# A change to a kernel

A Trainium2 kernel in Tile. Each change is traced through the code before it is run; then its result is given, and at the end why.

## The inputs

From the reference program:

~~~python
kernel_name = 'mk_gnn_ffn_d2_gnn_r8_2027c5'
~~~

The reference program's inputs, by name, type and shape:

~~~text
x: float32 [1250, 512]
src: int32 [41250]
dst: int32 [41250]
L0_gnn_wc: float32 [512, 512]
L0_gnn_wn: float32 [512, 512]
L0_gnn_bias: float32 [512]
L0_ffn_ln_g: float32 [512]
L0_ffn_ln_b: float32 [512]
L0_ffn_Wq: float32 [512, 512]
L0_ffn_Wk: float32 [512, 512]
L0_ffn_Wv: float32 [512, 512]
L0_ffn_Wo: float32 [512, 512]
L0_ffn_qn_g: float32 [64]
L0_ffn_kn_g: float32 [64]
L0_ffn_gate_W: float32 [512, 8]
L0_ffn_gate_b: float32 [8]
L0_ffn_W1: float32 [8, 512, 256]
L0_ffn_b1: float32 [8, 256]
L0_ffn_W2: float32 [8, 256, 512]
L0_ffn_b2: float32 [8, 512]
L1_gnn_W_self: float32 [512, 512]
L1_gnn_W_neigh: float32 [512, 512]
L1_gnn_bias: float32 [512]
L1_gnn_gamma: float32 [512]
L1_gnn_beta: float32 [512]
L1_ffn_pos_w: float32 [512, 1, 3]
L1_ffn_pos_b: float32 [512]
L1_ffn_qkv_w: float32 [1536, 512]
L1_ffn_qkv_b: float32 [1536]
L1_ffn_wo_w: float32 [512, 512]
L1_ffn_wo_b: float32 [512]
~~~

## The kernel

This version passes the check below.

~~~python
from contextlib import ExitStack
import concourse.bass as bass
import concourse.tile as tile
from concourse import bass_isa, mybir
from concourse._compat import with_exitstack
from concourse.bass import ds
from concourse.masks import make_identity
F32 = mybir.dt.float32
F16 = mybir.dt.float16
U16 = mybir.dt.uint16
I32 = mybir.dt.int32
AF = mybir.ActivationFunctionType
ALU = mybir.AluOpType
AX = mybir.AxisListType
N = 1250
P = 125
T = N // P
D = 512
K = D // 128
H = 8
DH = D // H
E = 8
FF = 256
NE = 41250
NCK = NE // P
GC = 10
G = NCK // GC
TOPK = 16
CHUNKS = ((0, 4), (4, 8), (8, 10))
EPS = 1e-5
LOWEST = -3.0e38
@with_exitstack
def tile_gnn_ffn_d2(ctx: ExitStack, tc: tile.TileContext, a: dict, out: bass.AP):
    nc = tc.nc
    PSUM = bass.MemoryType.PSUM
    const = ctx.enter_context(tc.tile_pool(name="const", bufs=1))
    keep = ctx.enter_context(tc.tile_pool(name="keep", bufs=1))
    wpool = ctx.enter_context(tc.tile_pool(name="wpool", bufs=3))
    work = ctx.enter_context(tc.tile_pool(name="work", bufs=2))
    def span(t0, t1):
        return slice(t0 * P, t1 * P)
    def load_w(w, name):
        t = wpool.tile([128, K, D], F32, tag="w", name=name)
        nc.sync.dma_start(t, w.rearrange("(k p) f -> p k f", p=128))
        return t
    def load_expert(e):
        t = wpool.tile([128, 2 * K * FF], F32, tag="w", name=f"we{e}")
        w1 = t[:, : K * FF].rearrange("p (k f) -> p k f", k=K)
        w2 = t[:, K * FF :].rearrange("p (f d) -> p f d", f=FF // 128)
        nc.sync.dma_start(w1, a["W1"][e].rearrange("(k p) f -> p k f", p=128))
        nc.sync.dma_start(w2, a["W2"][e].rearrange("(f p) d -> p f d", p=128))
        return w1, w2
    def row(v, name, n=D):
        t = const.tile([P, n], F32, name=name)
        nc.scalar.dma_start(t, bass.AP(tensor=v.tensor, offset=v.offset, ap=[[0, P], [1, n]]))
        return t
    def cols(v, name):
        t = const.tile(list(v.shape), F32, name=name)
        nc.scalar.dma_start(t, v)
        return t
    X = keep.tile([P, T, D], F32, name="X")
    ATu = keep.tile([P, T, N], U16, name="ATu")
    atf_pool = tc.tile_pool(name="atf", bufs=1)
    atf = atf_pool.__enter__()
    AT = atf.tile([P, T, N], F32, name="AT")
    with (
        tc.tile_pool(name="edges", bufs=1) as ix,
        tc.tile_pool(name="onehot", bufs=4) as oh,
        tc.tile_pool(name="ps_adj", bufs=2, space=PSUM) as ps_adj,
    ):
        dst_gi = ix.tile([G, GC * P], I32, name="dst_gi")
        dst_i = ix.tile([P, NCK], I32, name="dst_i")
        src_i = ix.tile([P, NCK], I32, name="src_i")
        nc.sync.dma_start(dst_gi, a["dst_g"])
        nc.scalar.dma_start(dst_i, a["dst_c"])
        nc.scalar.dma_start(src_i, a["src_c"])
        for h in range(2):
            s = slice(h * T // 2, (h + 1) * T // 2)
            nc.sync.dma_start(X[:, s, :], a["x"].rearrange("(t p) d -> p t d", p=P)[:, s, :])
        w_c = load_w(a["wc"], "w_c")
        w_n = load_w(a["wn"], "w_n")
        w_q = load_w(a["Wq"], "w_q")
        bias0 = row(a["bias0"], "bias0")
        ln_g = cols(a["ln_g"], "ln_g")
        ln_b = cols(a["ln_b"], "ln_b")
        qn_g = cols(a["qn_g"], "qn_g")
        kn_g = cols(a["kn_g"], "kn_g")
        gate_w = cols(a["gate_W"], "gate_w")
        gate_b = row(a["gate_b"], "gate_b", E)
        b1 = cols(a["b1"], "b1")
        b2 = cols(a["b2"], "b2")
        bias1 = row(a["bias1"], "bias1")
        gamma = row(a["gamma"], "gamma")
        beta1 = row(a["beta"], "beta1")
        pos_w = cols(a["pos_w"], "pos_w")
        pos_b = cols(a["pos_b"], "pos_b")
        qk_b = cols(a["qk_b"], "qk_b")
        v_b = row(a["v_b"], "v_b")
        wo_b = row(a["wo_b"], "wo_b")
        ident = const.tile([128, 128], F32, name="ident")
        make_identity(nc, ident)
        ones = const.tile([P, 1], F32, name="ones")
        nc.vector.memset(ones, 1.0)
        causal = const.tile([P, P], F32, name="causal")
        nc.gpsimd.memset(causal, 0.0)
        nc.gpsimd.affine_select(
            out=causal, in_=causal, compare_op=ALU.is_ge, fill=LOWEST, base=0,
            pattern=[[-1, P]], channel_multiplier=1,
        )
        ids = ix.tile([P, N], F16, name="ids")
        nc.gpsimd.iota(ids, pattern=[[1, N]], base=0, channel_multiplier=0,
                       allow_small_or_imprecise_dtypes=True)
        low = ix.tile([G, T], F32, name="low")
        nc.gpsimd.iota(low, pattern=[[P, T]], base=0, channel_multiplier=0,
                       allow_small_or_imprecise_dtypes=True)
        g_end = ix.tile([G, 1], F32, name="g_end")
        nc.gpsimd.iota(g_end, pattern=[[0, 1]], base=GC, channel_multiplier=GC,
                       allow_small_or_imprecise_dtypes=True)
        dst_gf = ix.tile([G, GC * P], F32, name="dst_gf")
        nc.vector.tensor_copy(dst_gf, dst_gi)
        d_min = ix.tile([G, 1], F32, name="d_min")
        d_max = ix.tile([G, 1], F32, name="d_max")
        nc.vector.tensor_reduce(d_min, dst_gf, AX.X, ALU.min)
        nc.vector.tensor_reduce(d_max, dst_gf, AX.X, ALU.max)
        dst_f = ix.tile([P, NCK], F32, name="dst_f")
        src_f = ix.tile([P, NCK], F32, name="src_f")
        nc.vector.tensor_copy(dst_f, dst_i)
        nc.vector.tensor_copy(src_f, src_i)
        live = ix.tile([G, T], F32, name="live")
        below = ix.tile([G, T], F32, name="below")
        nc.vector.tensor_scalar(live, low, d_max, None, op0=ALU.is_le)
        nc.vector.tensor_scalar(below, low, float(P), d_min, op0=ALU.add, op1=ALU.is_gt)
        nc.vector.tensor_mul(live, live, below)
        g_rest = ix.tile([G, 1], F32, name="g_rest")
        nc.vector.tensor_scalar(g_rest, g_end, -1.0, float(NCK + GC), op0=ALU.mult, op1=ALU.add)
        marks = ix.tile([G, 2, T], F32, name="marks")
        nc.vector.tensor_scalar(marks[:, 0, :], live, g_rest, None, op0=ALU.mult)
        nc.vector.tensor_scalar(marks[:, 1, :], live, g_end, None, op0=ALU.mult)
        tops = ix.tile([G, 2, T], F32, name="tops")
        nc.gpsimd.partition_all_reduce(tops, marks, G, bass_isa.ReduceOp.max)
        first = ix.tile([1, T], F32, name="first")
        nc.vector.tensor_scalar(first, tops[0:1, 0, :], -1.0, float(NCK), op0=ALU.mult, op1=ALU.add)
        limits = ix.tile([1, 2, T], I32, name="limits")
        nc.vector.tensor_tensor(limits[:, 0, :], first, tops[0:1, 1, :], ALU.min)
        nc.vector.tensor_copy(limits[:, 1, :], tops[0:1, 1, :])
        zero = ix.tile([P, 4 * P], F16, name="zero")
        nc.vector.memset(zero, 0.0)
        for m in range(T):
            begin = nc.values_load(limits[0:1, 0, m : m + 1], min_val=0, max_val=NCK - GC)
            end = nc.values_load(limits[0:1, 1, m : m + 1], min_val=0, max_val=NCK)
            acc = [ps_adj.tile([P, 512], F32, name=f"acc{j}") for j in range(3)]
            for j, (t0, t1) in enumerate(CHUNKS):
                n = (t1 - t0) * P
                nc.tensor.matmul(acc[j][:, :n], zero[:, :P], zero[:, :n], start=True, stop=False)
            with tc.For_i(begin, end, GC) as c_any:
                c0 = nc.s_assert_within(c_any, 0, NCK - GC)
                for c in range(GC):
                    d_hot = oh.tile([P, P], F16, name="d_hot")
                    s_hot = oh.tile([P, N], F16, name="s_hot")
                    nc.vector.tensor_scalar(d_hot, ids[:, span(m, m + 1)], dst_f[:, ds(c0 + c, 1)],
                                            None, op0=ALU.is_equal)
                    nc.vector.tensor_scalar(s_hot, ids, src_f[:, ds(c0 + c, 1)],
                                            None, op0=ALU.is_equal)
                    for j, (t0, t1) in enumerate(CHUNKS):
                        nc.tensor.matmul(acc[j][:, : (t1 - t0) * P], d_hot, s_hot[:, span(t0, t1)],
                                         start=False, stop=False)
            for j, (t0, t1) in enumerate(CHUNKS):
                n = (t1 - t0) * P
                nc.tensor.matmul(acc[j][:, :n], zero[:, :P], zero[:, :n], start=False, stop=True)
                nc.scalar.copy(AT[:, m, span(t0, t1)], acc[j][:, :n])
            nc.gpsimd.tensor_copy(ATu[:, m, :], AT[:, m, :])
    psum = ctx.enter_context(tc.tile_pool(name="psum", bufs=3, space=PSUM))
    def ps_mm():
        return psum.tile([128, 512], F32, tag="mm", name="ps_mm")
    def ps_tp():
        return psum.tile([128, 512], F32, tag="tp", name="ps_tp", bufs=2)
    def ps_o():
        return psum.tile([128, 512], F32, tag="o", name="ps_o", bufs=2)
    def ps_sm():
        return psum.tile([128, 512], F32, tag="sm", name="ps_sm", bufs=1)
    def norm(dest, x):
        st = work.tile([P, 6], F32, name="st")
        mv = work.tile([P, 2], F32, name="mv")
        rs = work.tile([P, 1], F32, name="rs")
        nc.vector.bn_stats(st, x)
        nc.vector.bn_aggr(mv, st)
        nc.vector.tensor_scalar(rs, mv[:, 1:2], EPS, None, op0=ALU.add)
        nc.vector.reciprocal(rs, rs)
        nc.scalar.sqrt(rs, rs)
        nc.vector.tensor_scalar(dest, x, mv[:, 0:1], rs, op0=ALU.subtract, op1=ALU.mult)
    def transposed(x):
        ps = ps_tp()
        for k in range(K):
            nc.tensor.transpose(ps[:, k * P : (k + 1) * P], x[:, k * 128 : (k + 1) * 128], ident[:P, :P])
        return ps[:, : K * P].rearrange("p (k n) -> p k n", k=K)
    def product(ps, xT, t, w):
        for k in range(K):
            nc.tensor.matmul(ps, xT[:, k, span(t, t + 1)], w[:, k, :], start=(k == 0), stop=(k == K - 1))
    with tc.tile_pool(name="g0", bufs=1) as g0:
        hT = g0.tile([128, K, N], F32, name="hT")
        nb = g0.tile([P, T, D], F32, name="nb")
        for t in range(T):
            h = work.tile([P, D], F32, name="h")
            norm(h, X[:, t, :])
            nc.gpsimd.tensor_add(X[:, t, :], X[:, t, :], bias0)
            nc.scalar.copy(hT[:, :, span(t, t + 1)], transposed(h))
            ps = ps_mm()
            product(ps[:P], hT, t, w_n)
            nc.scalar.copy(nb[:, t, :], ps[:P])
        for t in range(T):
            cnt = ps_sm()
            for d in range(T):
                nc.tensor.matmul(cnt[:P, :1], AT[:, d, span(t, t + 1)], ones, start=(d == 0), stop=(d == T - 1))
            rc = work.tile([P, 1], F32, name="rc")
            nc.vector.reciprocal(rc, cnt[:P, :1])
            own = ps_mm()
            product(own[:P], hT, t, w_c)
            agg = ps_o()
            for d in range(T):
                nc.tensor.matmul(agg[:P], AT[:, d, span(t, t + 1)], nb[:, d, :], start=(d == 0), stop=(d == T - 1))
            u = work.tile([P, D], F32, name="u")
            nc.vector.tensor_add(u, X[:, t, :], own[:P])
            nc.vector.scalar_tensor_tensor(X[:, t, :], agg[:P], rc, u, op0=ALU.mult, op1=ALU.add)
    atf_pool.__exit__(None, None, None)
    def attention_out(o, sums, t):
        r = work.tile([P, H], F32, name="r")
        nc.vector.reciprocal(r, sums)
        o_sb = work.tile([P, H, DH], F32, tag="heads", name="o_sb")
        nc.vector.tensor_mul(o_sb, o[:P].rearrange("p (h d) -> p h d", h=H),
                             r[:, :, None].to_broadcast([P, H, DH]))
        oT = work.tile([128, K, P], F32, tag="xT4", name="oT")
        nc.scalar.copy(oT, transposed(o_sb.rearrange("p h d -> p (h d)")))
        return oT
    def weighted_values(o, h, probs, V, n_tiles, ap):
        pT = ap.tile([P, T, P], F32, name="pT")
        for t0 in range(0, n_tiles, 4):
            t1 = min(t0 + 4, n_tiles)
            ps = ps_tp()
            for t in range(t0, t1):
                nc.tensor.transpose(ps[:P, span(t - t0, t - t0 + 1)], probs[:, span(t, t + 1)], ident[:P, :P])
            nc.scalar.copy(pT[:, t0:t1, :], ps[:P, : (t1 - t0) * P].rearrange("p (t n) -> p t n", n=P))
        for t in range(n_tiles):
            nc.tensor.matmul(o[:P, h * DH : (h + 1) * DH], pT[:, t, :], V[:, t, h * DH : (h + 1) * DH],
                             start=(t == 0), stop=(t == n_tiles - 1))
    def attend(scores, values, finish):
        steps = [(i, h) for i in range(T) for h in range(H)]
        made = {steps[0]: scores(*steps[0])}
        for n, (i, h) in enumerate(steps):
            if n + 1 < len(steps):
                made[steps[n + 1]] = scores(*steps[n + 1])
            values(i, h, made.pop((i, h)))
            if h == H - 1:
                finish(i)
    w_k = load_w(a["Wk"], "w_k")
    w_v = load_w(a["Wv"], "w_v")
    y_pool = tc.tile_pool(name="y0", bufs=1)
    y0 = y_pool.__enter__()
    yT = y0.tile([128, K, N], F32, name="yT")
    with tc.tile_pool(name="qkv0", bufs=1) as qkv0:
        qT = qkv0.tile([128, K, N], F32, name="qT")
        kT = qkv0.tile([128, K, N], F32, name="kT")
        V = qkv0.tile([P, T, D], F32, name="V")
        for t in range(T):
            h = work.tile([P, D], F32, name="h")
            norm(h, X[:, t, :])
            h2 = work.tile([P, D], F32, name="u")
            norm(h2, h)
            hT = work.tile([128, K, P], F32, tag="xT4", name="hT_t")
            ps = transposed(h2)
            for k in range(K):
                nc.scalar.activation(hT[:, k, :], ps[:, k, :], AF.Identity,
                                     bias=ln_b[:, k : k + 1], scale=ln_g[:, k : k + 1])
            for w, g, dest in ((w_q, qn_g, qT), (w_k, kn_g, kT)):
                ps = ps_mm()
                product(ps[:P], hT, 0, w)
                sq = work.tile([P, D], F32, name="sq")
                nc.scalar.square(sq, ps[:P])
                ss = work.tile([P, H], F32, name="ss")
                nc.vector.tensor_reduce(ss, sq.rearrange("p (h d) -> p h d", h=H), AX.X, ALU.add)
                nc.vector.tensor_scalar(ss, ss, 1e-12, None, op0=ALU.add)
                nc.vector.reciprocal(ss, ss)
                nc.scalar.sqrt(ss, ss)
                xn = work.tile([P, H, DH], F32, tag="heads", name="xn")
                nc.vector.tensor_mul(xn, ps[:P].rearrange("p (h d) -> p h d", h=H),
                                     ss[:, :, None].to_broadcast([P, H, DH]))
                nc.vector.tensor_scalar(dest[:, :, span(t, t + 1)], transposed(xn.rearrange("p h d -> p (h d)")),
                                        g, 1.0 if dest is qT else float(DH) ** 0.5, op0=ALU.mult, op1=ALU.mult)
            ps = ps_mm()
            product(ps[:P], hT, 0, w_v)
            nc.scalar.copy(V[:, t, :], ps[:P])
        w_o = load_w(a["Wo"], "w_o")
        experts = {0: load_expert(0), 1: load_expert(1)}
        with tc.tile_pool(name="att0", bufs=2) as at0:
            row_state = {}
            def scores0(i, h):
                if h == 0:
                    sums = work.tile([P, H], F32, name="sums")
                    row_state[i] = (ps_o(), sums)
                sums = row_state[i][1]
                j, b = h // 2, h % 2 * DH
                n = (i + 1) * P
                s = at0.tile([P, N], F32, name="s")
                for t0 in range(0, i + 1, 4):
                    t1 = min(t0 + 4, i + 1)
                    ps = ps_mm()
                    nc.tensor.matmul(ps[:P, : (t1 - t0) * P], qT[b : b + DH, j, span(i, i + 1)],
                                     kT[b : b + DH, j, span(t0, t1)], start=True, stop=True)
                    if t1 == i + 1:
                        if t1 - 1 > t0:
                            nc.scalar.copy(s[:, span(t0, i)], ps[:P, : (i - t0) * P])
                        nc.vector.tensor_add(s[:, span(i, i + 1)], ps[:P, span(i - t0, i - t0 + 1)], causal)
                    else:
                        nc.scalar.copy(s[:, span(t0, t1)], ps[:P, : (t1 - t0) * P])
                nm = at0.tile([P, 1], F32, name="nm")
                nc.vector.tensor_reduce(nm, s[:, :n], AX.X, ALU.max, negate=True)
                nc.scalar.activation(s[:, :n], s[:, :n], AF.Exp, bias=nm, accum_out=sums[:, h : h + 1])
                return s
            def values0(i, h, probs):
                weighted_values(row_state[i][0], h, probs, V, i + 1, at0)
            def finish0(i):
                oT = attention_out(*row_state.pop(i), i)
                ps = ps_sm()
                for f in range(K):
                    for k in range(K):
                        nc.tensor.matmul(ps[:, f * P : (f + 1) * P], w_o[:, k, f * 128 : (f + 1) * 128],
                                         oT[:, k, :], start=(k == 0), stop=(k == K - 1))
                nc.vector.tensor_copy(yT[:, :, span(i, i + 1)], ps[:, : K * P].rearrange("p (k n) -> p k n", k=K))
            attend(scores0, values0, finish0)
    with tc.tile_pool(name="moe", bufs=2) as moe:
        gate = moe.tile([P, T, E], F32, name="gate", bufs=1)
        for t in range(T):
            ps = ps_sm()
            for k in range(K):
                nc.tensor.matmul(ps[:P, :E], yT[:, k, span(t, t + 1)], gate_w[:, k, :],
                                 start=(k == 0), stop=(k == K - 1))
            g = moe.tile([P, E], F32, name="g")
            nc.vector.tensor_add(g, ps[:P, :E], gate_b)
            nm = moe.tile([P, 1], F32, name="nm")
            nc.vector.tensor_reduce(nm, g, AX.X, ALU.max, negate=True)
            total = moe.tile([P, 1], F32, name="total")
            nc.scalar.activation(g, g, AF.Exp, bias=nm, accum_out=total)
            nc.vector.reciprocal(total, total)
            nc.vector.tensor_scalar(gate[:, t, :], g, total, None, op0=ALU.mult)
            ps = ps_tp()
            nc.tensor.transpose(ps[:E, :P], gate[:, t, :], ident[:P, :P])
            gT = moe.tile([E, P], F32, name="gT")
            nc.vector.tensor_copy(gT, ps[:E, :P])
            ps = ps_o()
            nc.tensor.matmul(ps[:P], gT, b2, start=True, stop=True)
            nc.vector.tensor_add(X[:, t, :], X[:, t, :], ps[:P])
        for e in range(E):
            if e + 2 < E:
                experts[e + 2] = load_expert(e + 2)
            elif e + 2 == E:
                w_s = load_w(a["W_self"], "w_s")
            else:
                w_m = load_w(a["W_neigh"], "w_m")
            w1, w2 = experts.pop(e)
            hid = moe.tile([128, FF // 128, N], F32, name="hid")
            for f in range(FF // 128):
                for t0, t1 in CHUNKS:
                    n = (t1 - t0) * P
                    ps = ps_mm()
                    for k in range(K):
                        nc.tensor.matmul(ps[:, :n], w1[:, k, f * 128 : (f + 1) * 128], yT[:, k, span(t0, t1)],
                                         start=(k == 0), stop=(k == K - 1))
                    c = e * (FF // 128) + f
                    nc.scalar.activation(hid[:, f, span(t0, t1)], ps[:, :n], AF.Gelu_apprx_tanh,
                                         bias=b1[:, c : c + 1])
            for t in range(T):
                ps = ps_o()
                for f in range(FF // 128):
                    nc.tensor.matmul(ps[:P], hid[:, f, span(t, t + 1)], w2[:, f, :],
                                     start=(f == 0), stop=(f == FF // 128 - 1))
                nc.vector.scalar_tensor_tensor(X[:, t, :], ps[:P], gate[:, t, e : e + 1], X[:, t, :],
                                               op0=ALU.mult, op1=ALU.add)
    y_pool.__exit__(None, None, None)
    with tc.tile_pool(name="g1", bufs=1) as g1, tc.tile_pool(name="adj", bufs=2) as adj:
        w_q = load_w(a["qkv"][:, :D], "w_q1")
        hT = g1.tile([128, K, N], F32, name="hT1")
        nb = g1.tile([P, T, D], F32, name="nb1")
        for t in range(T):
            h = work.tile([P, D], F32, name="h")
            norm(h, X[:, t, :])
            nc.scalar.copy(hT[:, :, span(t, t + 1)], transposed(h))
            ps = ps_mm()
            product(ps[:P], hT, t, w_m)
            nc.scalar.copy(nb[:, t, :], ps[:P])
        for t in range(T):
            at = adj.tile([P, N], F32, name="at")
            nc.gpsimd.tensor_copy(at, ATu[:, t, :])
            deg = work.tile([P, 1], F32, name="rc")
            nc.vector.tensor_reduce(deg, at, AX.X, ALU.add)
            nc.vector.tensor_scalar(deg, deg, 1.0, None, op0=ALU.max)
            nc.vector.reciprocal(deg, deg)
            ad = adj.tile([P, T, P], F32, name="ad")
            for t0, t1 in CHUNKS:
                ps = ps_tp()
                for s in range(t0, t1):
                    nc.tensor.transpose(ps[:P, span(s - t0, s - t0 + 1)], at[:, span(s, s + 1)], ident[:P, :P])
                nc.scalar.copy(ad[:, t0:t1, :], ps[:P, : (t1 - t0) * P].rearrange("p (t n) -> p t n", n=P))
            own = ps_mm()
            product(own[:P], hT, t, w_s)
            agg = ps_o()
            for s in range(T):
                nc.tensor.matmul(agg[:P], ad[:, s, :], nb[:, s, :], start=(s == 0), stop=(s == T - 1))
            u = work.tile([P, D], F32, name="u")
            nc.vector.tensor_add(u, own[:P], bias1)
            nc.vector.scalar_tensor_tensor(u, agg[:P], deg, u, op0=ALU.mult, op1=ALU.add)
            h = work.tile([P, D], F32, name="h")
            norm(h, u)
            nc.gpsimd.tensor_mul(h, h, gamma)
            nc.gpsimd.tensor_add(h, h, beta1)
            nc.gpsimd.tensor_add(X[:, t, :], X[:, t, :], h)
    w_k = load_w(a["qkv"][:, D : 2 * D], "w_k1")
    w_v = load_w(a["qkv"][:, 2 * D :], "w_v1")
    with tc.tile_pool(name="qkv1", bufs=1) as qkv1:
        qT = qkv1.tile([128, K, N], F32, name="qT1")
        kT = qkv1.tile([128, K, N], F32, name="kT1")
        V = qkv1.tile([P, T, D], F32, name="V1")
        with tc.tile_pool(name="conv", bufs=1) as conv:
            hT = conv.tile([128, K, N + 2], F32, name="hTp")
            xT = conv.tile([128, K, N], F32, name="xT")
            nc.vector.memset(hT[:, :, 0:1], 0.0)
            nc.vector.memset(hT[:, :, N + 1 : N + 2], 0.0)
            for t in range(T):
                h = work.tile([P, D], F32, name="h")
                norm(h, X[:, t, :])
                nc.gpsimd.tensor_add(X[:, t, :], X[:, t, :], wo_b)
                nc.scalar.copy(hT[:, :, 1 + t * P : 1 + (t + 1) * P], transposed(h))
            for k in range(K):
                c = xT[:, k, :]
                nc.vector.tensor_scalar(c, hT[:, k, 1 : N + 1], pos_w[:, k, 1:2], pos_b[:, k : k + 1],
                                        op0=ALU.mult, op1=ALU.add)
                nc.vector.scalar_tensor_tensor(c, hT[:, k, 0:N], pos_w[:, k, 0:1], c, op0=ALU.mult, op1=ALU.add)
                nc.vector.scalar_tensor_tensor(c, hT[:, k, 2 : N + 2], pos_w[:, k, 2:3], c,
                                               op0=ALU.mult, op1=ALU.add)
                nc.gpsimd.tensor_add(c, c, hT[:, k, 1 : N + 1])
            for w, dest, c0, by in ((w_q, qT, 0, float(D) ** -0.5), (w_k, kT, K, 1.0)):
                for f in range(K):
                    for t0, t1 in CHUNKS:
                        n = (t1 - t0) * P
                        ps = ps_mm()
                        for k in range(K):
                            nc.tensor.matmul(ps[:, :n], w[:, k, f * 128 : (f + 1) * 128], xT[:, k, span(t0, t1)],
                                             start=(k == 0), stop=(k == K - 1))
                        nc.vector.tensor_scalar(dest[:, f, span(t0, t1)], ps[:, :n], qk_b[:, c0 + f : c0 + f + 1],
                                                by, op0=ALU.add, op1=ALU.mult)
            w_o = load_w(a["wo"], "w_o1")
            for t in range(T):
                ps = ps_mm()
                product(ps[:P], xT, t, w_v)
                nc.vector.tensor_add(V[:, t, :], ps[:P], v_b)
        with tc.tile_pool(name="att1", bufs=2) as at1:
            row_state = {}
            def scores1(i, h):
                if h == 0:
                    sums = work.tile([P, H], F32, name="sums")
                    row_state[i] = (ps_o(), sums)
                sums = row_state[i][1]
                j, b = h // 2, h % 2 * DH
                s = at1.tile([P, N], F32, name="s1")
                for t0, t1 in CHUNKS:
                    ps = ps_mm()
                    nc.tensor.matmul(ps[:P, : (t1 - t0) * P], qT[b : b + DH, j, span(i, i + 1)],
                                     kT[b : b + DH, j, span(t0, t1)], start=True, stop=True)
                    nc.scalar.copy(s[:, span(t0, t1)], ps[:P, : (t1 - t0) * P])
                best = at1.tile([P, TOPK], F32, name="best")
                rest = at1.tile([P, N], F32, name="rest")
                nc.vector.max(out=best[:, 0:8], in_=s)
                nc.vector.match_replace(out=rest, in_to_replace=best[:, 0:8], in_values=s, imm_value=LOWEST)
                nc.vector.max(out=best[:, 8:16], in_=rest)
                nc.vector.match_replace(out=rest, in_to_replace=best[:, 8:16], in_values=rest, imm_value=LOWEST)
                nm = at1.tile([P, 1], F32, name="nm1")
                nc.vector.tensor_scalar(nm, best[:, 0:1], -1.0, None, op0=ALU.mult)
                nc.scalar.activation(s, s, AF.Exp, bias=nm)
                nc.vector.scalar_tensor_tensor(s, rest, LOWEST, s, op0=ALU.is_equal, op1=ALU.mult,
                                               accum_out=sums[:, h : h + 1])
                return s
            def values1(i, h, probs):
                weighted_values(row_state[i][0], h, probs, V, T, at1)
            def finish1(i):
                oT = attention_out(*row_state.pop(i), i)
                ps = ps_sm()
                for k in range(K):
                    nc.tensor.matmul(ps[:P], oT[:, k, :], w_o[:, k, :], start=(k == 0), stop=(k == K - 1))
                nc.vector.tensor_add(X[:, i, :], X[:, i, :], ps[:P])
                nc.sync.dma_start(out[span(i, i + 1), :], X[:, i, :])
            attend(scores1, values1, finish1)
def kernel(**inputs):
    import numpy as np
    import concourse.bacc as bacc
    from concourse.bass_utils import run_bass_kernel_spmd
    v = {k: np.asarray(x) for k, x in inputs.items()}
    def columns(x):
        return x.reshape(-1, 128).T
    src, dst = v["src"], v["dst"]
    arrays = {
        "x": v["x"],
        "src_c": src.reshape(NCK, P).T,
        "dst_c": dst.reshape(NCK, P).T,
        "dst_g": dst.reshape(G, GC * P),
        "wc": v["L0_gnn_wc"],
        "wn": v["L0_gnn_wn"],
        "bias0": v["L0_gnn_bias"],
        "ln_g": columns(v["L0_ffn_ln_g"]),
        "ln_b": columns(v["L0_ffn_ln_b"]),
        "Wq": v["L0_ffn_Wq"],
        "Wk": v["L0_ffn_Wk"],
        "Wv": v["L0_ffn_Wv"],
        "Wo": v["L0_ffn_Wo"],
        "qn_g": np.tile(v["L0_ffn_qn_g"], 2).reshape(128, 1),
        "kn_g": np.tile(v["L0_ffn_kn_g"], 2).reshape(128, 1),
        "gate_W": v["L0_ffn_gate_W"].reshape(K, 128, E).transpose(1, 0, 2),
        "gate_b": v["L0_ffn_gate_b"],
        "W1": v["L0_ffn_W1"],
        "b1": columns(v["L0_ffn_b1"]),
        "W2": v["L0_ffn_W2"],
        "b2": v["L0_ffn_b2"],
        "W_self": v["L1_gnn_W_self"].T,
        "W_neigh": v["L1_gnn_W_neigh"].T,
        "bias1": v["L1_gnn_bias"],
        "gamma": v["L1_gnn_gamma"],
        "beta": v["L1_gnn_beta"],
        "pos_w": v["L1_ffn_pos_w"].reshape(K, 128, 3).transpose(1, 0, 2),
        "pos_b": columns(v["L1_ffn_pos_b"]),
        "qkv": v["L1_ffn_qkv_w"].T,
        "qk_b": columns(v["L1_ffn_qkv_b"][: 2 * D]),
        "v_b": v["L1_ffn_qkv_b"][2 * D :],
        "wo": v["L1_ffn_wo_w"].T,
        "wo_b": v["L1_ffn_wo_b"],
    }
    nc = bacc.Bacc("TRN2", target_bir_lowering=False, num_devices=1)
    feed, args = {}, {}
    for name, x in arrays.items():
        x = np.ascontiguousarray(x)
        feed[f"in_{name}"] = x
        args[name] = nc.dram_tensor(f"in_{name}", x.shape, mybir.dt.from_np(x.dtype), kind="ExternalInput").ap()
    out = nc.dram_tensor("out", (N, D), F32, kind="ExternalOutput").ap()
    with tile.TileContext(nc) as tc:
        tile_gnn_ffn_d2(tc, args, out)
    r = run_bass_kernel_spmd(nc, [feed], core_ids=[0])
    return r.results[0]["out"]
~~~

## The check

Each version is built for the chip and then run in the instruction-level simulator with its race detector on. The run must end, and the outputs must be finite and agree with the reference within bounds. A version can fail by a data race, a semaphore race, a deadlock, NaN or inf, wrong values, a read of memory that it has not written, or a refusal by the build. The simulator fills memory that was never written with NaN and refuses most reads of bytes that still belong to an earlier tile. Tile gives a tile its slot at its first write; tiles of one tag take their slots in the order in which the code first writes them, while other ready work may be reordered; a deadlock over slots is found when the kernel is built.

## Change 1, to the kernel above

~~~diff
--- before.py
+++ after.py
@@ -59,7 +59,9 @@
         nc.scalar.dma_start(t, v)
         return t
     X = keep.tile([P, T, D], F32, name="X")
-    ATu = keep.tile([P, T, N], U16, name="ATu")
+    atu_pool = tc.tile_pool(name="atu", bufs=1)
+    atu = atu_pool.__enter__()
+    ATu = atu.tile([P, T, N], U16, name="ATu")
     atf_pool = tc.tile_pool(name="atf", bufs=1)
     atf = atf_pool.__enter__()
     AT = atf.tile([P, T, N], F32, name="AT")
@@ -169,7 +171,8 @@
                 nc.tensor.matmul(acc[j][:, :n], zero[:, :P], zero[:, :n], start=False, stop=True)
                 nc.scalar.copy(AT[:, m, span(t0, t1)], acc[j][:, :n])
             nc.gpsimd.tensor_copy(ATu[:, m, :], AT[:, m, :])
-    psum = ctx.enter_context(tc.tile_pool(name="psum", bufs=3, space=PSUM))
+    psum_pool = tc.tile_pool(name="psum", bufs=3, space=PSUM)
+    psum = psum_pool.__enter__()
     def ps_mm():
         return psum.tile([128, 512], F32, tag="mm", name="ps_mm")
     def ps_tp():
@@ -412,6 +415,7 @@
             nc.gpsimd.tensor_mul(h, h, gamma)
             nc.gpsimd.tensor_add(h, h, beta1)
             nc.gpsimd.tensor_add(X[:, t, :], X[:, t, :], h)
+    atu_pool.__exit__(None, None, None)
     w_k = load_w(a["qkv"][:, D : 2 * D], "w_k1")
     w_v = load_w(a["qkv"][:, 2 * D :], "w_v1")
     with tc.tile_pool(name="qkv1", bufs=1) as qkv1:
@@ -451,42 +455,107 @@
                 ps = ps_mm()
                 product(ps[:P], xT, t, w_v)
                 nc.vector.tensor_add(V[:, t, :], ps[:P], v_b)
-        with tc.tile_pool(name="att1", bufs=2) as at1:
-            row_state = {}
-            def scores1(i, h):
-                if h == 0:
-                    sums = work.tile([P, H], F32, name="sums")
-                    row_state[i] = (ps_o(), sums)
-                sums = row_state[i][1]
-                j, b = h // 2, h % 2 * DH
-                s = at1.tile([P, N], F32, name="s1")
-                for t0, t1 in CHUNKS:
-                    ps = ps_mm()
-                    nc.tensor.matmul(ps[:P, : (t1 - t0) * P], qT[b : b + DH, j, span(i, i + 1)],
-                                     kT[b : b + DH, j, span(t0, t1)], start=True, stop=True)
-                    nc.scalar.copy(s[:, span(t0, t1)], ps[:P, : (t1 - t0) * P])
-                best = at1.tile([P, TOPK], F32, name="best")
-                rest = at1.tile([P, N], F32, name="rest")
-                nc.vector.max(out=best[:, 0:8], in_=s)
-                nc.vector.match_replace(out=rest, in_to_replace=best[:, 0:8], in_values=s, imm_value=LOWEST)
-                nc.vector.max(out=best[:, 8:16], in_=rest)
-                nc.vector.match_replace(out=rest, in_to_replace=best[:, 8:16], in_values=rest, imm_value=LOWEST)
-                nm = at1.tile([P, 1], F32, name="nm1")
-                nc.vector.tensor_scalar(nm, best[:, 0:1], -1.0, None, op0=ALU.mult)
-                nc.scalar.activation(s, s, AF.Exp, bias=nm)
-                nc.vector.scalar_tensor_tensor(s, rest, LOWEST, s, op0=ALU.is_equal, op1=ALU.mult,
-                                               accum_out=sums[:, h : h + 1])
-                return s
-            def values1(i, h, probs):
-                weighted_values(row_state[i][0], h, probs, V, T, at1)
+        psum_pool.__exit__(None, None, None)
+        parts = ((0, 1024, 1250, 1024), (1, 226, 738, 1536), (0, 0, 512, 0),
+                 (1, 738, 1250, 2048), (0, 512, 1024, 512), (1, 0, 226, 1310))
+        with (
+            tc.tile_pool(name="att1", bufs=2) as at1,
+            tc.tile_pool(name="ps_s1", bufs=1, space=PSUM) as ps_s1,
+            tc.tile_pool(name="ps_t1", bufs=2, space=PSUM) as ps_t1,
+            tc.tile_pool(name="ps_o1", bufs=1, space=PSUM) as ps_o1,
+        ):
+            sel = at1.tile([H, D], F32, name="sel", bufs=1)
+            nc.gpsimd.memset(sel, 1.0)
+            for base, step, mult in ((0, 1, -DH), (DH - 1, -1, DH)):
+                nc.gpsimd.affine_select(out=sel, in_=sel, compare_op=ALU.is_ge, fill=0.0, base=base,
+                                        pattern=[[step, D]], channel_multiplier=mult)
+            def tp1():
+                return ps_t1.tile([128, 512], F32, tag="t", name="ps_t1")
+            def scores1(i, j):
+                S = ps_s1.tile([P, 5 * 512], F32, name="S")
+                first = None
+                for a_, k0, k1, c in parts:
+                    b = a_ * DH
+                    mm = nc.tensor.matmul(S[:, c : c + k1 - k0], qT[b : b + DH, j, span(i, i + 1)],
+                                     kT[b : b + DH, j, k0:k1], start=True, stop=True)
+                    first = first or mm
+                tc.add_manual_dep(mm.ins, first.ins.name, mybir.DependencyInfo(
+                    mybir.DependencyClass.Sync, mybir.DependencyReason.DATA), reason="bank")
+                if j == 0:
+                    best = at1.tile([P, H, TOPK], F32, name="best")
+                    row_state[i] = [best, None]
+                best = row_state[i][0]
+                made = []
+                for a_ in range(2):
+                    s = S[:, a_ * 1310 : a_ * 1310 + N]
+                    top = best[:, 2 * j + a_, :]
+                    rest = at1.tile([P, N], F32, tag=f"rest{a_}", name="rest")
+                    nc.vector.max(out=top[:, 0:8], in_=s)
+                    nm = at1.tile([P, 1], F32, tag=f"nm{a_}", name="nm1")
+                    nc.gpsimd.tensor_scalar(nm, top[:, 0:1], -1.0, None, op0=ALU.mult)
+                    nc.vector.match_replace(out=rest, in_to_replace=top[:, 0:8], in_values=s, imm_value=LOWEST)
+                    e = at1.tile([P, N], F32, tag=f"e{a_}", name="e")
+                    nc.scalar.activation(e, s, AF.Exp, bias=nm)
+                    made.append((top, rest, nm, e))
+                for top, rest, nm, e in made:
+                    nc.vector.max(out=top[:, 8:16], in_=rest)
+                    nc.vector.match_replace(out=rest, in_to_replace=top[:, 8:16], in_values=rest, imm_value=LOWEST)
+                    nc.scalar.activation(rest, rest, AF.Exp, bias=nm)
+                    nc.gpsimd.tensor_sub(e, e, rest)
+                return [m[3] for m in made]
+            def values1(i, j, probs):
+                if j == 0:
+                    row_state[i][1] = ps_o1.tile([128, 512], F32, name="O")
+                O = row_state[i][1]
+                pT = [at1.tile([P, T, P], F32, tag=f"pT{a_}", name="pT1") for a_ in range(2)]
+                for a_ in range(2):
+                    for t0, t1 in CHUNKS:
+                        ps = tp1()
+                        for t in range(t0, t1):
+                            nc.tensor.transpose(ps[:P, span(t - t0, t - t0 + 1)], probs[a_][:, span(t, t + 1)],
+                                                ident[:P, :P])
+                        nc.scalar.copy(pT[a_][:, t0:t1, :],
+                                       ps[:P, : (t1 - t0) * P].rearrange("p (t n) -> p t n", n=P))
+                for t in range(T):
+                    for a_ in range(2):
+                        h = 2 * j + a_
+                        nc.tensor.matmul(O[a_ * DH : (a_ + 1) * DH, j * P : (j + 1) * P],
+                                         V[:, t, h * DH : (h + 1) * DH], pT[a_][:, t, :],
+                                         start=(t == 0), stop=(t == T - 1))
             def finish1(i):
-                oT = attention_out(*row_state.pop(i), i)
-                ps = ps_sm()
+                best, O = row_state.pop(i)
+                d = at1.tile([P, H, TOPK], F32, name="d_best")
+                nc.gpsimd.tensor_sub(d, best, best[:, :, 0:1].to_broadcast([P, H, TOPK]))
+                nc.scalar.activation(d, d, AF.Exp)
+                r = at1.tile([P, H], F32, name="r1")
+                nc.vector.tensor_reduce(r, d, AX.X, ALU.add)
+                nc.vector.reciprocal(r, r)
+                ps = tp1()
+                nc.tensor.transpose(ps[:H, :P], r, ident[:P, :P])
+                rT = at1.tile([H, P], F32, name="rT")
+                nc.scalar.copy(rT, ps[:H, :P])
+                ps = tp1()
+                for k in range(K):
+                    nc.tensor.matmul(ps[:, k * P : (k + 1) * P], sel[:, k * 128 : (k + 1) * 128], rT,
+                                     start=True, stop=True)
+                R = at1.tile([128, K * P], F32, name="R", bufs=1)
+                nc.scalar.copy(R, ps[:, : K * P])
+                oT = at1.tile([128, K, P], F32, name="oT1", bufs=1)
+                nc.vector.tensor_mul(oT.rearrange("p k n -> p (k n)"), O[:, : K * P], R)
+                ps = tp1()
                 for k in range(K):
                     nc.tensor.matmul(ps[:P], oT[:, k, :], w_o[:, k, :], start=(k == 0), stop=(k == K - 1))
                 nc.vector.tensor_add(X[:, i, :], X[:, i, :], ps[:P])
                 nc.sync.dma_start(out[span(i, i + 1), :], X[:, i, :])
-            attend(scores1, values1, finish1)
+            row_state = {}
+            steps = [(i, j) for i in range(T) for j in range(H // 2)]
+            made = {steps[0]: scores1(*steps[0])}
+            for n, (i, j) in enumerate(steps):
+                if n + 1 < len(steps):
+                    made[steps[n + 1]] = scores1(*steps[n + 1])
+                values1(i, j, made.pop((i, j)))
+                if j == H // 2 - 1:
+                    finish1(i)
 def kernel(**inputs):
     import numpy as np
     import concourse.bacc as bacc
~~~

### Trace

1. The diff, hunk by hunk.
- Hunk 1: `ATu` moves from `keep` to a new pool `atu`, opened before `atf`.
- Hunk 2: `psum` (tags mm 3, tp 2, o 2, sm 1 = 8 banks) is opened by hand, not through `ctx`.
- Hunk 3: `atu_pool.__exit__` after the `g1`/`adj` block.
- Hunk 4: `psum_pool.__exit__` inside `qkv1`; new PSUM pools `ps_s1` (`S`, [125, 2560] fp32), `ps_t1` (2 bufs), `ps_o1` (`O`); new SBUF tiles `sel`, `best`, `rest0/1`, `nm0/1`, `e0/1`, `pT0/1`, `d_best`, `r1`, `rT`, `R`, `oT1`; two heads per step; one manual Sync edge.

2. Pool lifetimes. SBUF order: atu, atf, (atf closes), y0, (closes), g1/adj, (close), atu closes. The last read of `ATu` is `nc.gpsimd.tensor_copy(at, ATu[:, t, :])` in `g1`, ahead of the exit. `psum` closes while the SBUF pool `qkv1`, opened later, is open; it is the only PSUM pool alive then. Whether the builder checks nesting across memory spaces is not in the printed lines. After the exit no `ps_mm`, `ps_tp`, `ps_o`, `ps_sm` call remains: the new code uses `tp1`, `S`, `O` only.

3. PSUM total. `S` is 2560 × 4 = 10240 B = 5 banks; `ps_t1` 2; `O` 1. The sum is 8 of 8.

4. SBUF per partition in the last phase. `att1`: rest 2 tags × 2 × 5000 = 20000, e 20000, pT 20000, sel 2048, best 1024, d_best 1024, rT 1000, R 2000, oT1 2000, small tiles under 300: about 69.4 KB. The old `att1` held s1, rest, pT at 10000 each, about 30 KB. Growth is about 39 KB, less 25000 freed by `ATu`. Others: X 20480, wpool 24576, qT + kT + V 60480, const about 17 KB, work about 21 KB. The total is near 213,000 B, and the Trainium skill, "SBUF — State Buffer", gives about 208 KiB usable. This needs bytes.

5. Byte sum, unpadded. const: six rows of 2048 (bias0, bias1, gamma, beta1, v_b, wo_b) 12288; b2 2048; ident 512; causal 500; gate_w 128; b1 64; pos_w 48; gate_b 32; qk_b 32; ln_g, ln_b, pos_b 48; qn_g, kn_g, ones 12: 15712. work × 2: h, u, sq, heads 2048 each, xT4 2000, st 24, mv 8, rs 4, rc 4, ss, r, sums 32 each = 10328, so 20656. att1: 60000 + 2048 + 1024 + 1024 + 1000 + 2000 + 2000 + nm 16 + r1 64 = 69176. Sum: 15712 + 20480 + 24576 + 20656 + 60480 + 69176 = 211,080 B. That leaves about 1,700 B. Padding to 32 B per tile adds about 24 B on each of twelve 5000 B slots and under 30 B on about forty small ones, roughly 1 KB. It fits narrowly, provided the space of `atu` is reused.

6. The score matmuls into `S`, by column (bank = column // 512), any i and j:
- mm1: rows 64·0, keys 1024–1250, columns 1024–1250, bank 2.
- mm2: rows 64, keys 226–738, columns 1536–2048, bank 3.
- mm3: rows 0, keys 0–512, bank 0.
- mm4: rows 64, keys 738–1250, columns 2048–2560, bank 4.
- mm5: rows 0, keys 512–1024, bank 1.
- mm6: rows 64, keys 0–226, columns 1310–1536, bank 2.
Head 1 starts at 1310: 1310 + 226 = 1536 and 1310 + 738 = 2048, so `S[:, 1310:2560]` is contiguous in key order. No output crosses a bank. Columns 1250–1310 are never written and never read.

7. Do two row tiles write one bank unordered? The operands have 64 partitions, starting at 0 or 64, so these are two row tiles; the Trainium skill, "PSUM — Partial Sum Buffer", says that different row tiles must not write one bank at once. Only mm1 and mm6 share a bank. After the loop `mm` is mm6 and `first` is mm1, and `tc.add_manual_dep(mm.ins, first.ins.name, ... Sync ...)` joins them. In the direction that `issue_after` uses, the instruction named second is the one waited for, so mm6 waits on mm1's completion. mm6's `start=True` clears bits in bank 2 but not data; mm1 is a finished single group.

8. Across steps. `S` has one slot. mm1 of step n+1 needs the release of step n's `S`, which follows its readers `max`, `match_replace` and `activation(e, s, ...)`, all after the six writes. Vector and scalar reads of bank 2 belong to one tile, and Tile serialises same-bank pairs of two engines. `nm` is made on gpsimd from `top`, which lies in SBUF, as do the `tensor_sub` operands.

9. Slot cycles. Order: scores(0,0), scores(0,1), values(0,0), scores(0,2), values(0,1). `e{a}` has 2 slots: step n+2's write needs the transposes of values(n), traced before it. `best` has 2 slots: row i+1 is written in scores(i+1,0) while row i lives until finish1(i); row i+2 comes after. `O` has one slot and is taken in values1(i+1,0), after finish1(i) reads it. Each `tp1` tile is read before the second one after it is written. No wait points forward.

10. The mask. `rest` equals s except for LOWEST at the top 16. `Exp(rest - max)` is the same value as `e` at unselected places and 0 at selected ones; -3e38 minus a small max stays finite. `e - rest` is exactly 0 or exp(s - max). The sums come from `d = best - best[:, :, 0:1]`, Exp, add over 16, each at least 1.

11. Accumulation in `O`. a_=0 writes partitions 0–63, a_=1 partitions 64–127, columns j·125 to (j+1)·125, at most 500. The groups interleave, both with start at t=0, but in quadrants 0–1 against 2–3; the clear is per bank and quadrant, so neither disturbs the other. Both use the same 125 rows, as column tiles. At j=1 the start clears only the bits of j=0's finished columns. Partition p of block j is feature 128j + p, as `w_o[:, k, :]` expects.

12. `sel[h, d]`: pass 1 keeps d - 64h ≥ 0, pass 2 keeps 63 - d + 64h ≥ 0, so head h owns d in 64h..64h+63. The matmul gives R[p, k·125+n] = r[n, head of 128k+p]. The two passes read their own partitions 0–7. `tensor_mul(oT, O, R)` has one PSUM input; columns 0–500 are all written by j=3.

13. Weighing. No fault was followed to a failure. The riskiest new access is mm6 in bank 2 beside mm1, closed by the `add_manual_dep` line. The remaining risks are the SBUF margin of about 1 KB and the builder's handling of the manual edge and the pool exits. The forecast is a pass.

Verdict before the run: it passes the check (chance of passing: 62 in 100).

### Result

The version failed with a data race.

~~~text
PsumBankConflict: PSUM bank conflict (core 0): PE WRITE(S_7210) and the earlier PE WRITE(S_7210) both use PSUM bank 2, partitions 0-31, and nothing orders them: the earlier instruction is PE instruction #5333 and engine PE is only synchronized with PE instructions through #5332. PSUM collision: two Tensor Engine matmuls from different row tiles (stationary operands at SBUF partitions 0 and 64, tiling mode 64x128) write the same PSUM bank quadrant (partitions 0-124 and 0-124) without ordering. The PE array runs different row tiles of one tiling mode concurrently; on trn2 this is NRT error 1004 (PSUM_COLLISION) at 4 or more fp32 columns per matmul and silently wrong sums at 1-2 columns.
Prior Instruction I-7211 :  PE Matmult wait:S[DVE_49]>=1074 out=[dt.float32@S_7210_set+1024:[[2560, 125], [1, 226]]] in=[dt.float32@kT1_6791_set+1024:[[5000, 64], [1, 226]], dt.float32@qT1_6790_set:[[5000, 64], [1, 125]]] start_tensor_calc=True stop_tensor_calc=True tile_size=(64, 128) tile_position=(0, 0) 
Current Instruction I-7216 :  PE Matmult out=[dt.float32@S_7210_set+1310:[[2560, 125], [1, 226]]] in=[dt.float32@kT1_6791_set+320000:[[5000, 64], [1, 226]], dt.float32@qT1_6790_set+320000:[[5000, 64], [1, 125]]] start_tensor_calc=True stop_tensor_calc=True tile_size=(64, 128) tile_position=(64, 0)  update:S[PE_49]+=6
~~~

## Trying a fix

The message names two score matmuls of one `S`. The prior one, I-7211, writes 226 columns from 1024 at tile position (0, 0). The current one, I-7216, writes 226 columns from 1310 at (64, 0). Both lie in bank 2, columns 1024-1535. These are the first and last entries of `parts`, which the change packed into five banks. Step 7 took its `add_manual_dep` as the cure, but I-7216 prints no wait, and PE is synchronized only through #5332, one short of the prior #5333. The edge within the PE queue likely yields no wait. A repair can supply completion ordering or separate banks. Placing head 1 at column 1536 gives each row tile three banks and needs no edge. `S` then takes 6 banks and `O` 1, so `ps_t1` must drop to one of the 8.

~~~diff
--- before.py
+++ after.py
@@ -457,10 +457,10 @@
                 nc.vector.tensor_add(V[:, t, :], ps[:P], v_b)
         psum_pool.__exit__(None, None, None)
-        parts = ((0, 1024, 1250, 1024), (1, 226, 738, 1536), (0, 0, 512, 0),
-                 (1, 738, 1250, 2048), (0, 512, 1024, 512), (1, 0, 226, 1310))
+        parts = ((0, 1024, 1250, 1024), (1, 0, 512, 1536), (0, 0, 512, 0),
+                 (1, 512, 1024, 2048), (0, 512, 1024, 512), (1, 1024, 1250, 2560))
         with (
             tc.tile_pool(name="att1", bufs=2) as at1,
             tc.tile_pool(name="ps_s1", bufs=1, space=PSUM) as ps_s1,
-            tc.tile_pool(name="ps_t1", bufs=2, space=PSUM) as ps_t1,
+            tc.tile_pool(name="ps_t1", bufs=1, space=PSUM) as ps_t1,
             tc.tile_pool(name="ps_o1", bufs=1, space=PSUM) as ps_o1,
         ):
@@ -473,13 +473,9 @@
                 return ps_t1.tile([128, 512], F32, tag="t", name="ps_t1")
             def scores1(i, j):
-                S = ps_s1.tile([P, 5 * 512], F32, name="S")
-                first = None
+                S = ps_s1.tile([P, 6 * 512], F32, name="S")
                 for a_, k0, k1, c in parts:
                     b = a_ * DH
-                    mm = nc.tensor.matmul(S[:, c : c + k1 - k0], qT[b : b + DH, j, span(i, i + 1)],
+                    nc.tensor.matmul(S[:, c : c + k1 - k0], qT[b : b + DH, j, span(i, i + 1)],
                                      kT[b : b + DH, j, k0:k1], start=True, stop=True)
-                    first = first or mm
-                tc.add_manual_dep(mm.ins, first.ins.name, mybir.DependencyInfo(
-                    mybir.DependencyClass.Sync, mybir.DependencyReason.DATA), reason="bank")
                 if j == 0:
                     best = at1.tile([P, H, TOPK], F32, name="best")
@@ -488,5 +484,5 @@
                 made = []
                 for a_ in range(2):
-                    s = S[:, a_ * 1310 : a_ * 1310 + N]
+                    s = S[:, a_ * 1536 : a_ * 1536 + N]
                     top = best[:, 2 * j + a_, :]
                     rest = at1.tile([P, N], F32, tag=f"rest{a_}", name="rest")
~~~

Row tile 0 now writes banks 0-2 and row tile 64 banks 3-5, so the two never meet in a bank of `S`. Head 1 stays contiguous from 1536 to 2786. PSUM is 6 + 1 + 1 = 8 banks, and SBUF is unchanged. The single `ps_t1` slot cannot close a cycle, because every tile is copied, multiplied or added out before the next is written. A later fault in the untested softmax or output code remains the main risk. Chance of passing: 83 in 100.

The patched version passed the check.

The run confirms that separate banks for the two row tiles clear the conflict and that 6 + 1 + 1 banks build without deadlock; it does not show why the manual edge gave no wait, and the patched version was not run on a chip. The patch cures the fault. It gives up the second `ps_t1` buffer, so a transpose chunk cannot be written while the previous one is copied out. The words "copied, multiplied or added out" are wrong in one point: no `ps_t1` tile is multiplied out; only `O` is.

## Why change 1 failed

The Trainium skill, "PSUM — Partial Sum Buffer", decides the case: different row tiles must not write one bank at once, and software has to synchronise them. Before the change each score matmul had its own `ps_mm()` tile, and so its own bank.

On a chip an overlap at 226 columns raises error 1004; whether the pair overlaps with four matmuls issued between them is not run.

The trace in hindsight. Step 7 found the right pair and closed it wrongly: "the instruction named second is the one waited for, so mm6 waits on mm1's completion." It assumed two things without a check: the direction of the edge, taken by analogy with `issue_after`, and that a `Sync` edge between two instructions on the PE queue becomes a semaphore wait.

The printed code showed two row tiles writing one bank of one PSUM tile, `S`, which is the case Tile leaves to queue order. One row tile per bank is safe, as in the patched version. No printed line establishes a completion wait on mm1, so the suspicion should have stayed open and led to a forecast of a bank conflict.

Step 13 repeated the error with "closed by the `add_manual_dep` line", while listing the builder's handling of that edge only as a side risk. The bank map of step 6 and the 211,080 B of step 5 recount correctly.

To carry over. When a change packs matmul outputs from different row tiles into one PSUM tile, map the columns to banks and treat any bank quadrant with writers from two row tiles of one tiling mode as a conflict unless a completion wait or an explicit drain orders the writes. A manual edge between two PE instructions closes it only if a completion wait is shown to result.
